# A change to a kernel

A Trainium2 kernel in Tile for eight cores. Each change is traced through the code before it is run; then its result is given, and at the end why.

## The inputs

From the reference program:

~~~python
kernel_name = 'mk_seq_postln_d1_jaxref_r4_1a34f2'
~~~

The reference program's inputs, by name, type and shape, before any split over the cores:

~~~text
L0_attn_x: bfloat16 [4, 1024, 256]
L0_attn_Wq: bfloat16 [256, 256]
L0_attn_Wk: bfloat16 [256, 256]
L0_attn_Wv: bfloat16 [256, 256]
L0_attn_Wo: bfloat16 [256, 256]
L0_ffn_ln_w: bfloat16 [256]
L0_ffn_ln_b: bfloat16 [256]
L0_ffn_router_w: bfloat16 [256, 8]
L0_ffn_gate_w: bfloat16 [8, 256, 512]
L0_ffn_up_w: bfloat16 [8, 256, 512]
L0_ffn_down_w: bfloat16 [8, 512, 256]
L0_ffn_sh_gate: bfloat16 [256, 512]
L0_ffn_sh_up: bfloat16 [256, 512]
L0_ffn_sh_down: bfloat16 [512, 256]
~~~

## The kernel

This version passes the check below. Parts that the changes do not touch are left out, as marked.

~~~python
import numpy as np
import ml_dtypes
import concourse.bass as bass
import concourse.tile as tile
from concourse import mybir
DT = mybir.dt
F32, BF, F16, F32R, U32, I32 = DT.float32, DT.bfloat16, DT.float16, DT.float32r, DT.uint32, DT.int32
A = mybir.AluOpType
ACTF = mybir.ActivationFunctionType
AX = mybir.AxisListType
EPS = 1e-5
SAFE = 1e20
PAD = 70
ALLENG = mybir.ALL_ENGINES
SWAP = [(i + 16) % 32 for i in range(32)]
def input_shard_spec():
    return {"L0_attn_x": (("core_a", "core_b"), None, None)}
def _tables():
    inv = (1.0 / np.float32(10000.0) ** (np.arange(0, 16, 2, dtype=np.float32) / np.float32(16))).astype(np.float32)
    ang = (np.arange(1024, dtype=np.float32)[:, None] * inv[None, :]).astype(np.float32)
    ang = np.repeat(ang, 2, axis=-1)
    cs = np.concatenate([np.cos(ang), np.sin(ang)], axis=1).astype(np.float32).T
    tabk = np.ascontiguousarray(np.tile(cs, (4, 1)))
# ... lines 24 to 36 left out
def kernel(tc, ins, outs):
# ... lines 38 to 50 left out
    cf = np.concatenate([
        eye,
        np.tile(np.arange(8), (128, 1)),
        np.tile(64 * np.arange(8) + 64, (128, 1)),
        p + 128 * np.arange(8)[None, :],
        np.tile(8 + np.arange(7), (128, 1)),
        np.tile(64 * (1 + np.arange(7)), (128, 8)),
# ... lines 58 to 62 left out
    d_iota = nc.inline_tensor(np.tile(np.arange(960), (128, 1)).astype(np.float16), name="d_iota")
    h = nc.sync.partition_id() % 2
    x = ins["L0_attn_x"][0]
    ET = mybir.EngineType
    with (
        tc.sbuf_pool(name="w", bufs=1) as wp,
        tc.sbuf_pool(name="wk", bufs=2) as wk,
        tc.psum_pool(name="psS", bufs=3) as psS,
        tc.psum_pool(name="psO", bufs=1) as psO,
        tc.psum_pool(name="psM", bufs=1) as psM,
        nc.allow_non_contiguous_dma(reason="row layouts"),
        tc.manual_schedule(),
    ):
        cnt_ = [0]
        def nm(s):
            cnt_[0] += 1
            return f"{s}_{cnt_[0]}"
        def SB(dt=F32):
            return psS.tile([128, 2, 512 if dt == F32 else 1024], dt, name=nm("S"), tag="S")
        def OB(dt=F32):
            return psO.tile([128, 512 if dt == F32 else 1024], dt, name=nm("O"), tag="O")
        def MB(dt=F32):
            return psM.tile([128, 512 if dt == F32 else 1024], dt, name=nm("M"), tag="M")
        nc.scalar.preload_act_table_set("exp_and_others")
        srow = wp.tile([128, 512], F16, name="srow")
        warm = srow[:].bitcast(BF)
        nc.vector.memset(warm, 0.0)
        def heat(n, ps):
            for _ in range(n):
                nc.tensor.matmul(ps, lhsT=warm[:, 0:128], rhs=warm[:, 0:ps.shape[-1]], start=True, stop=True, skip_group_check=True)
        hb = OB()
        heat(PAD, hb[:, 0:8])
        heat(3, hb[:])
        wqk = wp.tile([128, 2, 2, 256], BF, name="wqk")
        ca = wp.tile([128, 384], BF, name="ca")
        ident, sel = ca[:, 0:128], ca[:, 128:384]
        xrow = wp.tile([128, 8, 256], BF, name="xrow")
        xown = wp.tile([128, 4, 1, 256], BF, name="xown")
        tabk = wp.tile([128, 1024], F32, name="tabk")
        tabq = wp.tile([128, 576], F32, name="tabq")
        mask = tabq[:, 256:320]
        wv = wp.tile([128, 2, 256], BF, name="wv")
        wo = wp.tile([128, 2, 256], BF, name="wo")
        xj = x.rearrange("(j p) d -> p j d", p=128)
        xo = x.rearrange("(t p two) d -> p t two d", p=128, two=2)
        nc.scalar.dma_start(out=ca[:], in_=d_ca[:, :])
        nc.sync.dma_start(out=wqk[:, 0], in_=ins["L0_attn_Wq"].rearrange("(t p) d -> p t d", p=128))
# ... lines 110 to 120 left out
        cft = wp.tile([128, cf.shape[1]], F32, name="cft")
# ... lines 122 to 124 left out
        mhalf, denrow, onecol = cft[:, 215:219], cft[:, 219:223], cft[:, 223:224]
        cbt = wp.tile([128, 256], BF, name="cbt")
        nc.sync.dma_start(out=cbt[:], in_=d_cb[:, :])
        trius, ones = cbt[:, 0:128], cbt[:, 128:256]
        lnrow = wp.tile([1, 512], BF, name="lnrow")
        nc.sync.dma_start(out=lnrow[:, 0:256], in_=ins["L0_ffn_ln_w"].rearrange("(o d) -> o d", o=1))
        nc.sync.dma_start(out=lnrow[:, 256:512], in_=ins["L0_ffn_ln_b"].rearrange("(o d) -> o d", o=1))
        lnc = wp.tile([128, 2, 2], BF, name="lnc")
        nc.sync.dma_start(out=lnc[:, 0], in_=ins["L0_ffn_ln_w"].rearrange("(t p) -> p t", p=128))
        nc.sync.dma_start(out=lnc[:, 1], in_=ins["L0_ffn_ln_b"].rearrange("(t p) -> p t", p=128))
        wrb = wp.tile([128, 2, 8], BF, name="wrb")
        nc.sync.dma_start(out=wrb[:], in_=ins["L0_ffn_router_w"].rearrange("(t p) e -> p t e", p=128))
        shg = wp.tile([128, 2, 2, 512], BF, name="shg")
        nc.sync.dma_start(out=shg[:, 0], in_=ins["L0_ffn_sh_gate"].rearrange("(t p) i -> p t i", p=128))
        nc.sync.dma_start(out=shg[:, 1], in_=ins["L0_ffn_sh_up"].rearrange("(t p) i -> p t i", p=128))
        shd = wp.tile([128, 4, 256], BF, name="shd")
        nc.sync.dma_start(out=shd[:], in_=ins["L0_ffn_sh_down"].rearrange("(t p) d -> p t d", p=128))
        wex = wp.tile([128, 8, 3072], BF, name="wex")
        for e in range(8):
            nc.sync.dma_start(out=wex[:, e, 0:1024].rearrange("p (t i) -> p t i", t=2), in_=ins["L0_ffn_gate_w"][e].rearrange("(t p) i -> p t i", p=128))
            nc.sync.dma_start(out=wex[:, e, 1024:2048].rearrange("p (t i) -> p t i", t=2), in_=ins["L0_ffn_up_w"][e].rearrange("(t p) i -> p t i", p=128))
            nc.sync.dma_start(out=wex[:, e, 2048:3072].rearrange("p (t i) -> p t i", t=4), in_=ins["L0_ffn_down_w"][e].rearrange("(t p) i -> p t i", p=128))
        wpad = wp.tile([128, 2, 2, 512], BF, name="wpad")
        wvT = wp.tile([128, 2, 256], BF, name="wvT")
        wopad = wp.tile([128, 2, 16, 32], BF, name="wopad")
        xT = wp.tile([128, 2, 1024], BF, name="xT")
        xoT = wp.tile([128, 2, 512], BF, name="xoT")
        k32 = wp.tile([128, 4, 512], F32, name="k32")
        k32r = wp.tile([128, 4, 1024], F32R, name="k32r")
        qall = wp.tile([128, 2, 4, 256], F32, name="qall")
        qf, qr = qall[:, 0], qall[:, 1].bitcast(F32R)
        v32 = wp.tile([128, 8, 16, 32], F32, name="v32")
        woT = wp.tile([128, 4, 256], F32, name="woT")
        woTr = wp.tile([128, 4, 256], F32R, name="woTr")
        lnwb = wp.tile([128, 512], F32, name="lnwb")
        lncf = wp.tile([128, 2, 2], F32, name="lncf")
        wr = wp.tile([128, 2, 8], F32, name="wr")
        aall = wp.tile([128, 2, 4, 256], F32, name="aall")
        attnT, attnR = aall[:, 0], aall[:, 1].bitcast(F32R)
        Pb = wp.tile([128, 3, 4, 512], F32, name="Pb")
        chk = wp.tile([128, 8], F32, name="chk")
        x1 = wp.tile([128, 4, 256], F32, name="x1")
        xs = wp.tile([128, 4, 256], BF, name="xs")
        xfTb = wqk[:].rearrange("p a b c -> p (a b c)").rearrange("p (t f) -> p t f", t=2)
        lg = wp.tile([128, 4, 8], F32, name="lg")
        m8 = wp.tile([128, 4, 8], F32, name="m8")
        i8 = wp.tile([128, 4, 8], U32, name="i8")
        idx = wp.tile([128, 4], F32, name="idx")
        ohb = wp.tile([128, 4, 8], BF, name="ohb")
        score = wp.tile([128, 4], F32, name="score")
        nc.gpsimd.memset(v32[:, :, :, 16:20], 0.0)
        nc.gpsimd.memset(v32[:, :, :, 20:32], 1.0)
        for g in range(4):
            nc.gpsimd.memset(v32[:, :, 4 * g:4 * g + 4, 16 + g:17 + g], 1.0)
        nc.gpsimd.memset(wopad[:], 0.0)
        def wprep(t):
            ps = SB()
            for w in range(2):
                for dh in range(2):
                    nc.tensor.matmul(ps[:, w, 256 * dh:256 * dh + 256], lhsT=wqk[:, w, t, 128 * dh:128 * dh + 128], rhs=sel, start=(dh == 0), stop=True, skip_group_check=True)
            return ps
        def wprep_out(t, ps):
            nc.vector.tensor_copy(wpad[:, 0, :, 256 * t:256 * t + 256], ps[:, 0, :].rearrange("p (a b) -> p a b", a=2))
            nc.scalar.copy(wpad[:, 1, :, 256 * t:256 * t + 256], ps[:, 1, :].rearrange("p (a b) -> p a b", a=2))
        def transp(src_blocks, ps):
            n = len(src_blocks)
            pv = ps[:, 0:256 * n].rearrange("p (a b) -> p a b", a=2)
            for dh in range(2):
                for i, s in enumerate(src_blocks):
                    nc.tensor.transpose(pv[:, dh, 128 * i:128 * i + 128], s[:, 128 * dh:128 * dh + 128], ident)
            return pv
        def vproj(j, ps):
            pv = ps[:].rearrange("p (j c) -> p j c", j=2)
            for jj in range(2):
                for dh in range(2):
                    nc.tensor.matmul(pv[:, jj, :], lhsT=xT[:, dh, 128 * (j + jj):128 * (j + jj) + 128], rhs=wvT[:, dh, :], start=(jj == 0 and dh == 0), stop=(dh == 1), skip_group_check=True)
            nc.scalar.copy(v32[:, j:j + 2, :, 0:16], pv.rearrange("p j (h c) -> p j h c", h=16))
        def proj(ps, w, g, src):
            for dh in range(2):
                nc.tensor.matmul(ps, lhsT=wpad[:, w, dh, 128 * g:128 * g + 128], rhs=src[:, dh, :], start=(dh == 0), stop=(dh == 1))
        def ropeq(ps, g, tab, dst):
            qt = wk.tile([128, 256], F32, name=nm("qt"), tag="y")
            qs = wk.tile([128, 256], F32, name=nm("qs"), tag="z")
            nc.vector.tensor_tensor(out=qt[:], in0=ps, in1=tab, op=A.mult)
            nc.vector.stream_shuffle(out=qs[:], in_=qt[:], mask=SWAP)
            nc.gpsimd.tensor_tensor(out=dst, in0=qt[:], in1=qs[:], op=A.add)
# ... lines 211 to 218 left out
        def qk0(g, pq, pk):
            proj(pq, 0, g, xoT[:, :, 0:256])
            proj(pk, 1, g, xT[:, :, 0:512])
# ... lines 222 to 228 left out
        qt0 = wk.tile([128, 256], F32, name=nm("qt"), tag="y")
        qs0 = wk.tile([128, 256], F32, name=nm("qs"), tag="z")
# ... lines 231 to 241 left out
        def st_pair(w, gs, src, tab, dst):
            S = {}
            def pe():
                S["ps"] = MB()
                for i, g in enumerate(gs):
                    proj2(S["ps"][:, 256 * i:256 * i + 256], w, g, src, i == 0)
            def post():
                for i, g in enumerate(gs):
                    ropeq(S["ps"][:, 256 * i:256 * i + 256], g, tab, dst[:, g, :])
            return (pe, post)
        def proj2(ps, w, g, src, first):
            for dh in range(2):
                nc.tensor.matmul(ps, lhsT=wpad[:, w, dh, 128 * g:128 * g + 128], rhs=src[:, dh, :], start=(first and dh == 0), stop=(dh == 1), skip_group_check=True)
        def st_k0(g, bank=MB):
            S = {}
            def pe():
                S["ps"] = bank()
                proj(S["ps"][:], 1, g, xT[:, :, 0:512])
            def post():
                nc.vector.tensor_tensor(out=k32[:, g, :], in0=S["ps"][:], in1=tabk[:, 0:512], op=A.mult)
            return (pe, post)
        def st_k(g):
            S = {}
            def pe():
                S["ps"] = MB()
                proj(S["ps"][:], 1, g, xT[:, :, 512:1024])
                nc.gpsimd.tensor_copy(k32r[:, g, 0:512], k32[:, g, :])
            def post():
                nc.vector.tensor_tensor(out=k32r[:, g, 512:1024], in0=S["ps"][:], in1=tabk[:, 512:1024], op=A.mult)
            return (pe, post)
        def st_v(j):
            S = {}
            def pe():
                S["ps"] = MB()
                pv = S["pv"] = S["ps"][:].rearrange("p (j c) -> p j c", j=2)
                for jj in range(2):
                    for dh in range(2):
                        nc.tensor.matmul(pv[:, jj, :], lhsT=xT[:, dh, 128 * (j + jj):128 * (j + jj) + 128], rhs=wvT[:, dh, :], start=(jj == 0 and dh == 0), stop=(dh == 1), skip_group_check=True)
            def post():
                nc.scalar.copy(v32[:, j:j + 2, :, 0:16], S["pv"].rearrange("p j (h c) -> p j h c", h=16))
            return (pe, post)
        def st_tr(dst, blocks, eng):
            S = {}
            def pe():
                S["pv"] = transp(blocks, MB(BF))
            def post():
                n = 64 * len(blocks)
                nc.scalar.copy(dst[:, :, 0:n], S["pv"][:, :, 0:n])
                nc.vector.tensor_copy(dst[:, :, n:2 * n], S["pv"][:, :, n:2 * n])
            return (pe, post)
        def st_wo():
            S = {}
            def pe():
                wf = wopad[:].rearrange("p t h c -> p t (h c)")
                ps = MB(BF)
                pv = S["pv"] = ps[:].rearrange("p (g c) -> p g c", g=4)
                for g in range(4):
                    for t in range(2):
                        nc.tensor.transpose(pv[:, g, 128 * t:128 * t + 128], wf[:, t, 128 * g:128 * g + 128], ident)
            def post():
                nc.scalar.copy(woT[:], S["pv"])
                nc.gpsimd.tensor_copy(woTr[:], woT[:])
            return (pe, post)
        def st_ln():
            S = {}
            def pe():
                S["ps"] = MB()
                nc.tensor.matmul(S["ps"][:], lhsT=ones[0:1, :], rhs=lnrow[:], start=True, stop=True)
            def post():
                nc.scalar.copy(lnwb[:], S["ps"][:])
                nc.vector.tensor_copy(lncf[:], lnc[:])
                nc.vector.tensor_copy(wr[:], wrb[:])
            return (pe, post)
        def post_steps(T, early, held=None):
            S = {}
            def hold(key, shape):
                if held is None or key not in held:
                    S[key] = wk.tile(shape, F32, name=nm(key), tag=key)
                else:
                    S[key] = held[key]
# ... lines 322 to 325 left out
            def wo_mm(gs):
                for g in gs:
                    nc.tensor.matmul(S["ps"][:, 0:256], lhsT=at[:, g, c:c + 128], rhs=wt[:, g, :], start=(g == 0), stop=(g == 3))
            def set_ps(ps):
                S["ps"] = ps
            def pe0():
                S["ps"] = bank()
                wo_mm([0, 1])
            def pe1():
                wo_mm([2, 3])
            def stats():
                hold("y", [128, 256])
                nc.vector.tensor_tensor(out=S["y"][:], in0=S["ps"][:, 0:256], in1=xown[:, T, 0, :], op=A.add)
                st = wk.tile([128, 6], F32, name=nm("st"), tag="st")
                hold("mv", [128, 2])
                nc.vector.bn_stats(out=st[:], in_=S["y"][:])
                nc.vector.bn_aggr(out=S["mv"][:], in_=st[:])
                vv = wk.tile([128, 2], F32, name=nm("vv"), tag="vv")
                nc.vector.tensor_scalar(vv[:, 0:1], S["mv"][:, 1:2], 1.0 + EPS, EPS * EPS, op0=A.mult, op1=A.add)
                nc.vector.tensor_scalar(vv[:, 1:2], S["mv"][:, 1:2], EPS, None, op0=A.add)
                hold("rs", [128, 2])
                nc.gpsimd.tensor_tensor(out=S["rs"][:], in0=vv[:], in1=mhalf[:, 0:2], op=A.pow)
            def zed():
                S["z"] = wk.tile([128, 256], F32, name=nm("z"), tag="z")
                nc.vector.tensor_scalar(S["z"][:], S["y"][:], S["mv"][:, 0:1], S["rs"][:, 0:1], op0=A.subtract, op1=A.mult)
            def x1f():
                nc.vector.tensor_scalar(x1[:, T, :], S["y"][:], S["mv"][:, 0:1], S["rs"][:, 1:2], op0=A.subtract, op1=A.mult)
            def xfrow():
                S["xf"] = wk.tile([128, 256], F32, name=nm("xf"), tag="xf")
                nc.gpsimd.tensor_tensor(out=S["xf"][:], in0=S["z"][:], in1=lnwb[:, 0:256], op=A.mult)
                nc.gpsimd.tensor_tensor(out=S["xf"][:], in0=S["xf"][:], in1=lnwb[:, 256:512], op=A.add)
            def pe_tr():
                S["pt"] = bank()
                for dh in range(2):
                    nc.tensor.transpose(S["pt"][:, 128 * dh:128 * dh + 128], S["z"][:, 128 * dh:128 * dh + 128], identf)
            def xft():
                S["xfT"] = wk.tile([128, 256], F32, name=nm("xfT"), tag="xfT")[:].rearrange("p (a b) -> p a b", a=2)
                for dh in range(2):
                    if early or dh == 1:
                        nc.vector.tensor_scalar(S["xfT"][:, dh, :], S["pt"][:, 128 * dh:128 * dh + 128], lncf[:, 0, dh:dh + 1], lncf[:, 1, dh:dh + 1], op0=A.mult, op1=A.add)
                    else:
                        nc.scalar.activation(S["xfT"][:, dh, :], S["pt"][:, 128 * dh:128 * dh + 128], ACTF.Identity, scale=lncf[:, 0, dh:dh + 1], bias=lncf[:, 1, dh:dh + 1])
            def xfb():
                (nc.gpsimd.tensor_copy if early else nc.scalar.copy)(xfTb[:, :, 128 * T:128 * T + 128], S["xfT"])
            def pe_lg():
                S["pl"] = bank()
                for dh in range(2):
                    nc.tensor.matmul(S["pl"][:, 0:8], lhsT=S["xfT"][:, dh, :], rhs=wr[:, dh, :], start=(dh == 0), stop=(dh == 1))
            def pick():
                nc.vector.tensor_copy(lg[:, T, :], S["pl"][:, 0:8])
                nc.vector.max(out=m8[:, T, :], in_=lg[:, T, :])
                nc.vector.max_index(out=i8[:, T, :], in_max=m8[:, T, :], in_values=lg[:, T, :])
                nc.vector.tensor_copy(idx[:, T:T + 1], i8[:, T, 0:1])
                nc.vector.tensor_scalar(ohb[:, T, :], iotae, idx[:, T:T + 1], None, op0=A.is_equal)
            def scoring():
                nc.scalar.activation(score[:, T:T + 1], m8[:, T, 0:1], ACTF.Tanh, scale=0.5)
                nc.gpsimd.tensor_scalar(score[:, T:T + 1], score[:, T:T + 1], 0.5, 0.5, op0=A.mult, op1=A.add)
                nc.gpsimd.tensor_scalar(xs[:, T, :], S["xf"][:], score[:, T:T + 1], None, op0=A.mult)
            return dict(S=S, set=set_ps, pe0=pe0, pe1=pe1, stats=stats, zed=zed, x1=x1f, xfrow=xfrow, pe_tr=pe_tr, xft=xft, xfb=xfb, pe_lg=pe_lg, pick=pick, scoring=scoring)
        mid = xrow[:].rearrange("p j d -> p (j d)").rearrange("p (t f) -> p t f", t=4)
        def shared_gu(half, i2):
            ps = SB()
            for i in range(2):
                it = 2 * i2 + i
                for gu in range(2):
                    for dh in range(2):
                        nc.tensor.matmul(ps[:, i, 256 * gu:256 * gu + 256], lhsT=shg[:, gu, dh, 128 * it:128 * it + 128], rhs=xfTb[:, dh, 256 * half:256 * half + 256], start=(gu == 0 and dh == 0), stop=(dh == 1), skip_group_check=True)
            return ps
        def shared_silu(ps):
            sg = wk.tile([128, 512], F32, name=nm("sgb"), tag="sg")
            nc.scalar.activation(sg[:].rearrange("p (a b) -> p a b", a=2), ps[:, :, 0:256], ACTF.Silu)
            return sg
        def shared_mul(half, i2, ps, sg):
            nc.vector.tensor_tensor(out=mid[:, 2 * i2:2 * i2 + 2, 256 * half:256 * half + 256], in0=ps[:, :, 256:512], in1=sg[:].rearrange("p (a b) -> p a b", a=2), op=A.mult)
        def norm_early(T):
            sl = attnT[:, :, 128 * T:128 * T + 128]
            den = wk.tile([128, 256], F32, name=nm("dene"), tag="den")[:, 0:128]
            rec = wk.tile([128, 256], F32, name=nm("rece"), tag="rec")[:, 0:128]
            rb = wk.tile([128, 512], F32, name=nm("rb"), tag="sg")
            def a():
                nc.vector.tensor_reduce(out=den, in_=sl.rearrange("p g q -> p q g"), axis=AX.X, op=A.add)
                nc.vector.reciprocal(out=rec, in_=den)
            def b():
                for g in range(4):
                    nc.vector.stream_shuffle(out=rb[:, 128 * g:128 * g + 128], in_=rec, mask=[16 + g] * 32)
                nc.gpsimd.tensor_tensor(out=sl, in0=sl, in1=rb[:].rearrange("p (g q) -> p g q", g=4), op=A.mult)
                junk = wk.tile([128, 256], BF, name=nm("jke"), tag="jk", bufs=1)
                nc.vector.scalar_tensor_tensor(junk[:, 0:128], den, 1e-3, rec, op0=A.mult, op1=A.add, accum_out=chk[:, T:T + 1])
            return a, b
        def pieces(q0, q1, js):
            r = []
            for j in js:
                a = max(q0, 64 * j)
                r.append((j, a, q1 - a))
            return r
# ... lines 421 to 426 left out
        def emit_qk(u):
            U = units[u]
            Sa, Sb = SB(), SB()
            U["S"] = (Sa, Sb)
            off = 0
            for i, (j, a, w) in enumerate(U["pcs"]):
                for hh in range(4):
                    r = slice(32 * hh, 32 * hh + 32)
                    if U["ti"] == 2:
                        l, rr = k32r[r, U["g"], 128 * j:128 * j + 128], qr[r, U["g"], a - 256:a - 256 + w]
                    else:
                        l, rr = k32[r, U["g"], 128 * j:128 * j + 128], qf[r, U["g"], a:a + w]
                    nc.tensor.matmul((Sa, Sb)[hh // 2][:, hh % 2, off:off + w], lhsT=l, rhs=rr, start=(i == 0), stop=True, skip_group_check=True)
                off += w
            U["w"] = off
        def emit_exp(u):
            U = units[u]
            P = U["P"] = Pb[:, u % 3]
            for i in range(2):
                nc.scalar.activation(P[:, 2 * i:2 * i + 2, 0:U["w"]], U["S"][i][:, :, 0:U["w"]], ACTF.Exp, scale=0.25)
        def emit_mask(u):
            U = units[u]
            P = U["P"]
# ... lines 450 to 467 left out
        def norm_late_a():
            late["den"] = wk.tile([128, 256], F32, name=nm("denl"), tag="den")
            late["rec"] = wk.tile([128, 256], F32, name=nm("recl"), tag="rec")
            nc.gpsimd.tensor_tensor(out=late["den"][:], in0=osbs[0][:], in1=osbs[1][:], op=A.add)
            nc.vector.scalar_tensor_tensor(late["den"][:], osbs[2][:], 1e-30, late["den"][:], op0=A.add, op1=A.add)
        def norm_late_b():
            nc.vector.reciprocal(out=late["rec"][:], in_=late["den"][:])
        def norm_late_c():
            rb = wk.tile([128, 512], F32, name=nm("rbl"), tag="sg")
            rb2 = wk.tile([128, 512], F32, name=nm("rbl"), tag="sg")
            for g in range(3):
                r = (rb[:, 0:256], rb[:, 256:512], rb2[:, 0:256])[g]
                nc.vector.stream_shuffle(out=r, in_=late["rec"][:], mask=[16 + g] * 32)
                nc.gpsimd.tensor_tensor(out=attnR[:, g, :], in0=osbs[g][:], in1=r, op=A.mult)
            junk = wk.tile([128, 256], BF, name=nm("jk"), tag="jk", bufs=1)
            nc.vector.scalar_tensor_tensor(junk[:], late["den"][:], 1e-3, late["rec"][:], op0=A.mult, op1=A.add, accum_out=chk[:, 2:3])
        def emit_pv(u):
            U = units[u]
            if U["first"]:
                Ocur["O"] = OB()
            O = Ocur["O"]
# ... lines 489 to 497 left out
            def drain_early():
                nc.scalar.copy(attnT[:, g, U["q0"]:U["q1"]], O[:, 0:128])
            def drain():
                osb = wk.tile([128, 256], F32, name=nm("osb"), tag="osb", bufs=3) if g < 3 else wk.tile([128, 256], F32, name=nm("osb"), tag="xfT")
                nc.scalar.copy(osb[:], O[:, 0:256])
                osbs.append(osb)
            return drain_early if U["ti"] < 2 else drain
        nc.gpsimd.tensor_copy(wopad[:, :, :, 0:16], wo[:].rearrange("p t (h c) -> p t h c", h=16))
        def seq(*fs):
            def f():
                for g in fs:
                    if g is not None:
                        g()
            return f
# ... lines 512 to 543 left out
        def exact_attention():
            scr = Pb[:].rearrange("p a b c -> p (a b c)")
            Sx, PTx, nb = scr[:, 0:1024], scr[:, 1024:2048], scr[:, 2048:2944].bitcast(BF)
            kx, mx, nmx, ox, den, rec = scr[:, 2944:3968], scr[:, 3968:3969], scr[:, 3969:3970], scr[:, 3976:4104], scr[:, 4104:4232], scr[:, 4232:4360]
            qx, vx = scr[:, 4360:4488], scr[:, 4488:5512].rearrange("p (j h c) -> p j h c", j=8, h=4)
            pm = MB()
            nc.vector.memset(nb[:, 0:768], 0.0)
            nc.vector.memset(nb[:, 768:1792], -1e30)
            nc.vector.memset(nb[64:128, 768:896], 0.0)
            for k in range(2):
                r = slice(64 * k, 64 * k + 64)
                nc.tensor.matmul(pm[r, 0:128], lhsT=mask, rhs=identf, start=True, stop=True, skip_group_check=True)
                nc.vector.tensor_scalar(nb[r, 768 + 128 * k:896 + 128 * k], pm[r, 0:128], 1.0, 1e30, op0=A.subtract, op1=A.mult)
            with tc.For_i(0, 4) as t:
                with tc.For_i(0, 4) as g:
                    Ox = OB()
                    own = (slice(None), bass.ds(t // 2, 1), bass.ds(g, 1), bass.ds((t % 2) * 128, 128))
                    nc.vector.tensor_copy(qx, qall[own].rearrange("p a b c -> p (a b c)"))
                    nc.scalar.copy(kx, k32r[:, bass.ds(g, 1), :].bitcast(F32).rearrange("p a b -> p (a b)"))
                    nc.gpsimd.tensor_copy(vx, v32[:, :, bass.ds(4 * g, 4), :])
                    for hh in range(4):
                        r = slice(32 * hh, 32 * hh + 32)
                        ps = SB()
                        for b in range(2):
                            nc.tensor.matmul(ps[:, b, :], lhsT=qx[r, :], rhs=kx[r, 512 * b:512 * b + 512], start=True, stop=True)
                        nc.vector.tensor_tensor(out=Sx, in0=ps[:].rearrange("p a b -> p (a b)"), in1=nb[:, bass.ds(768 - 256 * t, 1024)], op=A.add)
                        nc.vector.tensor_reduce(out=mx, in_=Sx, axis=AX.X, op=A.max)
                        nc.vector.tensor_scalar(nmx, mx, -0.25, None, op0=A.mult)
                        nc.scalar.activation(Sx, Sx, ACTF.Exp, bias=nmx, scale=0.25)
                        pt = SB()[:].rearrange("p a b -> p (a b)")
                        for j in range(8):
                            nc.tensor.transpose(pt[:, 128 * j:128 * j + 128], Sx[:, 128 * j:128 * j + 128], identf)
                        nc.vector.tensor_copy(PTx, pt)
                        for j in range(8):
                            nc.tensor.matmul(Ox[r, 0:128], lhsT=vx[:, j, hh, :], rhs=PTx[:, 128 * j:128 * j + 128], start=(j == 0), stop=(j == 7), skip_group_check=True)
                    nc.scalar.copy(ox, Ox[:, 0:128])
                    nc.vector.stream_shuffle(out=den, in_=ox, mask=[20] * 32)
                    nc.vector.reciprocal(out=rec, in_=den)
                    nc.vector.tensor_tensor(out=aall[own].rearrange("p a b c -> p (a b c)").bitcast(F32R), in0=ox, in1=rec, op=A.mult)
            for T in range(4):
                q = post_steps(T, False, (p3 if T == 3 else p2)["S"])
                for f in ("pe0", "pe1", "stats", "zed", "x1", "xfrow", "pe_tr", "xft", "xfb", "pe_lg", "pick", "scoring"):
                    q[f]()
            for i2 in range(2):
                pg = shared_gu(0, i2)
                shared_mul(0, i2, pg, shared_silu(pg))
        NU = len(units)
        late_at = {NU - 3: norm_late_a, NU - 2: norm_late_b, NU - 1: norm_late_c}
        emit_qk(0)
        pre = [st_pair(0, (2, 3), xoT[:, :, 0:256], tabq[:, 0:256], qf), st_k0(2, OB)]
        for f in pre:
            f[0]()
# ... lines 596 to 626 left out
        shA = [shared_gu(0, 0), shared_gu(0, 1)]
# ... lines 628 to 633 left out
        den = wk.tile([128, 256], F32, name=nm("den"), tag="den")
        rec = wk.tile([128, 256], F32, name=nm("rec"), tag="rec")
        nc.vector.stream_shuffle(out=den[:], in_=osb[:], mask=[19] * 32)
        sga = []
# ... lines 638 to 652 left out
        junk = wk.tile([128, 256], BF, name=nm("jk"), tag="jk", bufs=1)
        nc.vector.scalar_tensor_tensor(junk[:], den[:], 1e-3, rec[:], op0=A.mult, op1=A.add, accum_out=chk[:, 3:4])
        okn = wk.tile([128, 4], F32, name="okn")
        okc = wk.tile([128, 1], F32, name="okc")
# ... lines 657 to 660 left out
        flag = wp.tile([1, 1], I32, name="flag")
        nc.scalar.copy(flag[:], ya[0:1, 0, 256:257])
        heat(2, OB()[:])
        p3["pe_tr"](), p3["xft"]()
        p2["pe_lg"]()
# ... lines 666 to 668 left out
        p3["xfrow"](), p3["xfb"]()
        p3["pick"]()
        p2["scoring"](), p3["scoring"]()
        shared_mul(0, 1, shA[1], sga[1])
        nok = nc.values_load(flag[0:1, 0:1], engines=ALLENG, min_val=0, max_val=60)
        with tc.If(nok < 60, preferred_fallthrough_block=False):
            exact_attention()
        shB = [shared_gu(1, 0)]
        sgs = [shared_silu(shB[0])]
        ps = MB()
        for T in range(4):
            for t in range(T + 1):
                nc.tensor.matmul(ps[:, 8 * T:8 * T + 8], lhsT=(trius if t == T else ones), rhs=ohb[:, t, :], start=(T == 0 and t == 0), stop=(t == T), skip_group_check=True)
        for t in range(4):
            nc.tensor.matmul(ps[:, 32:40], lhsT=ones, rhs=ohb[:, t, :], start=False, stop=(t == 3), skip_group_check=True)
        shB.append(shared_gu(1, 1))
        sgs.append(shared_silu(shB[1]))
        rank = ps[:, 0:32]
        cnt = ps[:, 32:40]
        nv = wp.tile([128, 8, 7], F32, name="nv")
        nc.vector.tensor_tensor(out=nv[:], in0=cnt[:, :, None].to_broadcast([128, 8, 7]), in1=thr, op=A.is_gt)
        nov = wk.tile([128, 8], F32, name="nov")
        nc.vector.tensor_reduce(out=nov[:], in_=nv[:], axis=AX.X, op=A.add)
        cum = wp.tile([128, 9], F32, name="cum")
        nc.gpsimd.memset(cum[:, 0:1], 8.0)
        nc.vector.tensor_tensor_scan(out=cum[:, 1:9], data0=ones[:, 0:8], data1=nov[:], initial=8.0, op0=A.mult, op1=A.add)
        adj = wk.tile([128, 8], F32, name="adj")
        nc.vector.scalar_tensor_tensor(adj[:], cum[:, 0:8], 64.0, e64p, op0=A.mult, op1=A.subtract)
        sl = wp.tile([128, 4, 8], F32, name="sl")
        slf = sl[:].rearrange("p t e -> p (t e)")
        nc.vector.scalar_tensor_tensor(sl[:], rank.rearrange("p (t e) -> p t e", t=4), 64.0, adj[:, None, :].to_broadcast([128, 4, 8]), op0=A.is_ge, op1=A.mult)
        nc.vector.tensor_tensor(out=slf, in0=slf, in1=rank, op=A.add)
        nc.vector.tensor_tensor(out=sl[:], in0=sl[:], in1=ohb[:], op=A.mult)
        sl1 = wk.tile([128, 4], F32, name="sl1")
        nc.vector.tensor_reduce(out=sl1[:], in_=sl[:], axis=AX.X, op=A.add)
        slot = wk.tile([128, 4], F32, name="slot")
        nc.vector.scalar_tensor_tensor(slot[:], idx[:], 64.0, sl1[:], op0=A.mult, op1=A.add)
        ovw = wp.tile([1, 7, 8], F32, name="ovw")
        nc.vector.tensor_tensor(out=ovw[:], in0=cum[0:1, None, 0:8].to_broadcast([1, 7, 8]), in1=ovid[0:1, :, None].to_broadcast([1, 7, 8]), op=A.is_le)
        ove = wk.tile([1, 7], F32, name="ove")
        ovi = wk.tile([1, 7], I32, name="ovi")
        kb = k32r[:].bitcast(BF).rearrange("p g f -> p (g f)")
        Pd = kb[:, 0:3840].rearrange("p (t f) -> p t f", t=4)
        xsT = xT
        for T in range(4):
            nc.vector.tensor_scalar(Pd[:, T, :], iota, slot[:, T:T + 1], None, op0=A.is_equal)
        nc.vector.tensor_reduce(out=ove[:], in_=ovw[:], axis=AX.X, op=A.add)
        nc.vector.tensor_scalar(ovi[:], ove[:], -1.0, None, op0=A.add)
        vb = v32[:].bitcast(BF).rearrange("p j h c -> p (j h c)")
        pb = Pb[:].bitcast(BF).rearrange("p a b c -> p (a b c)")
        wov = [pb[:, 3072 * k:3072 * k + 3072] for k in range(4)] + [vb[:, 3072 * k:3072 * k + 3072] for k in range(2)] + [kb[:, 4096:7168]]
        for k in range(7):
            if k >= 4:
                r = nc.gpsimd.value_load(ovi[0:1, k:k + 1], min_val=0, max_val=7)
                nc.gpsimd.tensor_copy(wov[k], wex[:, bass.ds(r, 1), :].rearrange("p o f -> p (o f)"))
            else:
                r = nc.sync.value_load(ovi[0:1, k:k + 1], min_val=0, max_val=7)
                nc.sync.dma_start(out=wov[k], in_=wex[:, bass.ds(r, 1), :].rearrange("p o f -> p (o f)"))
        pdS = SB()
        pds = [pdS[:, 0, 0:480], pdS[:, 1, 0:480], OB()[:, 0:480], MB()[:, 0:480]]
        heat(2, pds[0])
        for T in range(4):
            for c in range(2):
                for dh in range(2):
                    nc.tensor.matmul(pds[2 * c + dh], lhsT=xs[:, T, 128 * dh:128 * dh + 128], rhs=Pd[:, T, 480 * c:480 * c + 480], start=(T == 0), stop=(T == 3))
        for i2 in range(2):
            shared_mul(1, i2, shB[i2], sgs[i2])
        for c in range(2):
            nc.scalar.copy(xsT[:, 0, 480 * c:480 * c + 480], pds[2 * c])
            nc.vector.tensor_copy(xsT[:, 1, 480 * c:480 * c + 480], pds[2 * c + 1])
        p2["x1"](), p3["x1"]()
        PT = qall[:].bitcast(BF).rearrange("p a g f -> p (a g f)")
        PTs = [PT[:, 512 * s:512 * s + 512] for s in range(8)]
        accs = []
        def shared_down():
            for T in range(4):
                for it in range(4):
                    nc.tensor.matmul(accs[T], lhsT=mid[:, it, 128 * T:128 * T + 128], rhs=shd[:, it, :], start=(T % 2 == 0 and it == 0), stop=False, skip_group_check=True)
# ... lines 747 to 750 left out
        def gate_up(w2):
            nw = 2 if w2 < 7 else 1
            ps = SB()
            for k in range(nw):
                w = 2 * w2 + k
                for gu in range(2):
                    for it in range(4):
                        for dh in range(2):
                            o = 1024 * gu + 512 * dh + 128 * it
                            nc.tensor.matmul(ps[:, gu, 256 * k + 64 * it:256 * k + 64 * it + 64], lhsT=wts[w][:, o:o + 128], rhs=xsT[:, dh, 64 * w:64 * w + 64], start=(k == 0 and it == 0 and dh == 0), stop=(dh == 1), skip_group_check=True)
            n = 256 * nw
            sg = wk.tile([128, 512], F32, name=nm("sgx"), tag="sg")
            nc.scalar.activation(sg[:, 0:n], ps[:, 0, 0:n], ACTF.Silu)
            md = wk.tile([128, 512], BF, name=nm("md"), tag="md")
            nc.vector.tensor_tensor(out=md[:, 0:n], in0=ps[:, 1, 0:n], in1=sg[:, 0:n], op=A.mult)
            mds[w2] = md
        def down(w2):
            nw = 2 if w2 < 7 else 1
            md = mds[w2]
            psy = OB() if w2 % 2 else MB()
            for it in range(4):
                for k in range(nw):
                    nc.tensor.matmul(psy[64 * k:64 * k + 64, 0:256], lhsT=md[:, 256 * k + 64 * it:256 * k + 64 * it + 64], rhs=wts[2 * w2 + k][:, 2048 + 256 * it:2048 + 256 * it + 256], start=(it == 0), stop=(it == 3), skip_group_check=True)
            nc.scalar.copy(ys[0:64 * nw, w2, :], psy[0:64 * nw, 0:256])
            nc.vector.tensor_scalar(PTs[w2], srow[:], slotid[:, w2:w2 + 1], None, op0=A.is_equal)
        def comb(w2, Ts=range(4)):
            for T in Ts:
                nc.tensor.matmul(accs[T], lhsT=PTs[w2][:, 128 * T:128 * T + 128], rhs=ys[:, w2, :], start=False, stop=(w2 == 7), skip_group_check=True)
        gate_up(0)
        psr = OB()
        for T in range(4):
            nc.tensor.matmul(psr[:, 128 * T:128 * T + 128], lhsT=slot[:, T:T + 1].to_broadcast([128, 128]), rhs=identf, start=(T == 0), stop=True, skip_group_check=True)
        nc.scalar.copy(srow[:], psr[:])
        gate_up(1)
        acc = SB()
        accs += [acc[:, T // 2, 256 * (T % 2):256 * (T % 2) + 256] for T in range(4)]
        shared_down()
        down(0)
        for w2 in range(2, 8):
            gate_up(w2)
            down(w2 - 1)
            comb(w2 - 2)
        down(7)
        for T in range(4):
            comb(6, [T])
            comb(7, [T])
        res = wpad[:, 0].rearrange("p a (t f) -> p (a t) f", f=256)
        every = kb.rearrange("p (t r f) -> p t r f", t=4, r=8)
        ov = [out[b].rearrange("(t p two) d -> p t two d", p=128, two=2) for b in range(4)]
        with tc.collective(replica_groups=[list(range(8))], shared_outs=[every], sems=4) as cc:
            fin = {}
            def fin_a(T):
                y = attnT[:, T, :]
                nc.vector.scalar_tensor_tensor(y, x1[:, T, :], 2.0, accs[T], op0=A.mult, op1=A.add)
                st = wk.tile([128, 6], F32, name=nm("sto"), tag="st")
                mv = wk.tile([128, 2], F32, name=nm("mvo"), tag=f"mvo{T}")
                nc.vector.bn_stats(out=st[:], in_=y)
                nc.vector.bn_aggr(out=mv[:], in_=st[:])
                rs = wk.tile([128, 1], F32, name=nm("rso"), tag=f"rso{T}")
                nc.vector.tensor_scalar(rs[:], mv[:, 1:2], EPS, None, op0=A.add)
                nc.gpsimd.tensor_tensor(out=rs[:], in0=rs[:], in1=mhalf[:, 0:1], op=A.pow)
                fin[T] = (y, mv, rs)
            def fin_b(T):
                y, mv, rs = fin[T]
                nc.vector.tensor_scalar(res[:, T, :], y, mv[:, 0:1], rs[:], op0=A.subtract, op1=A.mult)
                cc.remote_dma_broadcast_einops(every[:, T], res[:, T, :], remote_sem=cc.sems[T], repeat="R p f -> S p R f")
            fin_a(0)
            for T in range(1, 4):
                fin_a(T)
                fin_b(T - 1)
            fin_b(3)
            for T in range(4):
                cc.wait_inc(cc.sems[T], 16, acquire=[every[:, T]])
                for b in range(4):
                    (nc.sync if b % 2 else nc.scalar).dma_start(out=ov[b][:, T], in_=every[:, T, 2 * b:2 * b + 2, :])
~~~

## The check

Each version is built for the chip and then run in the instruction-level simulator with its race detector on. The run must end, and the outputs must be finite and agree with the reference within bounds. A version can fail by a data race, a semaphore race, a deadlock, NaN or inf, wrong values, a read of memory that it has not written, or a refusal by the build. The simulator fills memory that was never written with NaN and refuses most reads of bytes that still belong to an earlier tile. Tile gives a tile its slot at its first write; tiles of one tag take their slots in the order in which the code first writes them, while other ready work may be reordered; a deadlock over slots is found when the kernel is built.

## Change 1, to the kernel above

~~~diff
--- before.py
+++ after.py
@@ -1,8 +1,11 @@
+from contextlib import ExitStack
 import numpy as np
 import ml_dtypes
 import concourse.bass as bass
 import concourse.tile as tile
 from concourse import mybir
+from concourse.libnrt import PhysicalAddress
+from concourse.replica_groups import get_dma_mask_from_physical, logical_to_physical_core_id
 DT = mybir.dt
 F32, BF, F16, F32R, U32, I32 = DT.float32, DT.bfloat16, DT.float16, DT.float32r, DT.uint32, DT.int32
 A = mybir.AluOpType
@@ -72,6 +75,7 @@
         tc.psum_pool(name="psM", bufs=1) as psM,
         nc.allow_non_contiguous_dma(reason="row layouts"),
         tc.manual_schedule(),
+        ExitStack() as stack,
     ):
         cnt_ = [0]
         def nm(s):
@@ -93,7 +97,9 @@
         hb = OB()
         heat(PAD, hb[:, 0:8])
         heat(3, hb[:])
-        wqk = wp.tile([128, 2, 2, 256], BF, name="wqk")
+        wx = wp.tile([128, 2048], BF, name="wx")
+        wqk = wx[:, 0:1024].rearrange("p (a b c) -> p a b c", a=2, b=2)
+        xoT = wx[:, 1024:2048].rearrange("p (t f) -> p t f", t=2)
         ca = wp.tile([128, 384], BF, name="ca")
         ident, sel = ca[:, 0:128], ca[:, 128:384]
         xrow = wp.tile([128, 8, 256], BF, name="xrow")
@@ -148,7 +154,6 @@
         wvT = wp.tile([128, 2, 256], BF, name="wvT")
         wopad = wp.tile([128, 2, 16, 32], BF, name="wopad")
         xT = wp.tile([128, 2, 1024], BF, name="xT")
-        xoT = wp.tile([128, 2, 512], BF, name="xoT")
         k32 = wp.tile([128, 4, 512], F32, name="k32")
         k32r = wp.tile([128, 4, 1024], F32R, name="k32r")
         qall = wp.tile([128, 2, 4, 256], F32, name="qall")
@@ -165,7 +170,7 @@
         chk = wp.tile([128, 8], F32, name="chk")
         x1 = wp.tile([128, 4, 256], F32, name="x1")
         xs = wp.tile([128, 4, 256], BF, name="xs")
-        xfTb = wqk[:].rearrange("p a b c -> p (a b c)").rearrange("p (t f) -> p t f", t=2)
+        xfTb = wx[:, 0:1024].rearrange("p (t f) -> p t f", t=2)
         lg = wp.tile([128, 4, 8], F32, name="lg")
         m8 = wp.tile([128, 4, 8], F32, name="m8")
         i8 = wp.tile([128, 4, 8], U32, name="i8")
@@ -383,16 +388,16 @@
                 nc.gpsimd.tensor_scalar(xs[:, T, :], S["xf"][:], score[:, T:T + 1], None, op0=A.mult)
             return dict(S=S, set=set_ps, pe0=pe0, pe1=pe1, stats=stats, zed=zed, x1=x1f, xfrow=xfrow, pe_tr=pe_tr, xft=xft, xfb=xfb, pe_lg=pe_lg, pick=pick, scoring=scoring)
         mid = xrow[:].rearrange("p j d -> p (j d)").rearrange("p (t f) -> p t f", t=4)
-        def shared_gu(half, i2):
-            ps = SB()
+        def shared_gu(half, i2, ps=None):
+            ps = SB() if ps is None else ps
             for i in range(2):
                 it = 2 * i2 + i
                 for gu in range(2):
                     for dh in range(2):
                         nc.tensor.matmul(ps[:, i, 256 * gu:256 * gu + 256], lhsT=shg[:, gu, dh, 128 * it:128 * it + 128], rhs=xfTb[:, dh, 256 * half:256 * half + 256], start=(gu == 0 and dh == 0), stop=(dh == 1), skip_group_check=True)
             return ps
-        def shared_silu(ps):
-            sg = wk.tile([128, 512], F32, name=nm("sgb"), tag="sg")
+        def shared_silu(ps, sg=None):
+            sg = wk.tile([128, 512], F32, name=nm("sgb"), tag="sg") if sg is None else sg
             nc.scalar.activation(sg[:].rearrange("p (a b) -> p a b", a=2), ps[:, :, 0:256], ACTF.Silu)
             return sg
         def shared_mul(half, i2, ps, sg):
@@ -554,23 +559,21 @@
                 r = slice(64 * k, 64 * k + 64)
                 nc.tensor.matmul(pm[r, 0:128], lhsT=mask, rhs=identf, start=True, stop=True, skip_group_check=True)
                 nc.vector.tensor_scalar(nb[r, 768 + 128 * k:896 + 128 * k], pm[r, 0:128], 1.0, 1e30, op0=A.subtract, op1=A.mult)
+            ps, pt, Ox = SB(), SB()[:].rearrange("p a b -> p (a b)"), OB()
             with tc.For_i(0, 4) as t:
                 with tc.For_i(0, 4) as g:
-                    Ox = OB()
                     own = (slice(None), bass.ds(t // 2, 1), bass.ds(g, 1), bass.ds((t % 2) * 128, 128))
                     nc.vector.tensor_copy(qx, qall[own].rearrange("p a b c -> p (a b c)"))
                     nc.scalar.copy(kx, k32r[:, bass.ds(g, 1), :].bitcast(F32).rearrange("p a b -> p (a b)"))
                     nc.gpsimd.tensor_copy(vx, v32[:, :, bass.ds(4 * g, 4), :])
                     for hh in range(4):
                         r = slice(32 * hh, 32 * hh + 32)
-                        ps = SB()
                         for b in range(2):
                             nc.tensor.matmul(ps[:, b, :], lhsT=qx[r, :], rhs=kx[r, 512 * b:512 * b + 512], start=True, stop=True)
                         nc.vector.tensor_tensor(out=Sx, in0=ps[:].rearrange("p a b -> p (a b)"), in1=nb[:, bass.ds(768 - 256 * t, 1024)], op=A.add)
                         nc.vector.tensor_reduce(out=mx, in_=Sx, axis=AX.X, op=A.max)
                         nc.vector.tensor_scalar(nmx, mx, -0.25, None, op0=A.mult)
                         nc.scalar.activation(Sx, Sx, ACTF.Exp, bias=nmx, scale=0.25)
-                        pt = SB()[:].rearrange("p a b -> p (a b)")
                         for j in range(8):
                             nc.tensor.transpose(pt[:, 128 * j:128 * j + 128], Sx[:, 128 * j:128 * j + 128], identf)
                         nc.vector.tensor_copy(PTx, pt)
@@ -585,8 +588,9 @@
                 for f in ("pe0", "pe1", "stats", "zed", "x1", "xfrow", "pe_tr", "xft", "xfb", "pe_lg", "pick", "scoring"):
                     q[f]()
             for i2 in range(2):
-                pg = shared_gu(0, i2)
-                shared_mul(0, i2, pg, shared_silu(pg))
+                shared_silu(shared_gu(0, i2, shA[1]), sga[1])
+                if i2 == 0:
+                    shared_mul(0, 0, shA[1], sga[1])
         NU = len(units)
         late_at = {NU - 3: norm_late_a, NU - 2: norm_late_b, NU - 1: norm_late_c}
         emit_qk(0)
@@ -669,20 +673,17 @@
         p3["xfrow"](), p3["xfb"]()
         p3["pick"]()
         p2["scoring"](), p3["scoring"]()
-        shared_mul(0, 1, shA[1], sga[1])
         nok = nc.values_load(flag[0:1, 0:1], engines=ALLENG, min_val=0, max_val=60)
         with tc.If(nok < 60, preferred_fallthrough_block=False):
             exact_attention()
-        shB = [shared_gu(1, 0)]
-        sgs = [shared_silu(shB[0])]
         ps = MB()
         for T in range(4):
             for t in range(T + 1):
                 nc.tensor.matmul(ps[:, 8 * T:8 * T + 8], lhsT=(trius if t == T else ones), rhs=ohb[:, t, :], start=(T == 0 and t == 0), stop=(t == T), skip_group_check=True)
         for t in range(4):
             nc.tensor.matmul(ps[:, 32:40], lhsT=ones, rhs=ohb[:, t, :], start=False, stop=(t == 3), skip_group_check=True)
-        shB.append(shared_gu(1, 1))
-        sgs.append(shared_silu(shB[1]))
+        shB = [shared_gu(1, 0), shared_gu(1, 1)]
+        sgs = [shared_silu(v) for v in shB]
         rank = ps[:, 0:32]
         cnt = ps[:, 32:40]
         nv = wp.tile([128, 8, 7], F32, name="nv")
@@ -694,6 +695,7 @@
         nc.vector.tensor_tensor_scan(out=cum[:, 1:9], data0=ones[:, 0:8], data1=nov[:], initial=8.0, op0=A.mult, op1=A.add)
         adj = wk.tile([128, 8], F32, name="adj")
         nc.vector.scalar_tensor_tensor(adj[:], cum[:, 0:8], 64.0, e64p, op0=A.mult, op1=A.subtract)
+        shared_mul(0, 1, shA[1], sga[1])
         sl = wp.tile([128, 4, 8], F32, name="sl")
         slf = sl[:].rearrange("p t e -> p (t e)")
         nc.vector.scalar_tensor_tensor(sl[:], rank.rearrange("p (t e) -> p t e", t=4), 64.0, adj[:, None, :].to_broadcast([128, 4, 8]), op0=A.is_ge, op1=A.mult)
@@ -717,6 +719,7 @@
         vb = v32[:].bitcast(BF).rearrange("p j h c -> p (j h c)")
         pb = Pb[:].bitcast(BF).rearrange("p a b c -> p (a b c)")
         wov = [pb[:, 3072 * k:3072 * k + 3072] for k in range(4)] + [vb[:, 3072 * k:3072 * k + 3072] for k in range(2)] + [kb[:, 4096:7168]]
+        nc.gpsimd.memset(kb[:, 3840:4096], 0.0)
         for k in range(7):
             if k >= 4:
                 r = nc.gpsimd.value_load(ovi[0:1, k:k + 1], min_val=0, max_val=7)
@@ -724,6 +727,7 @@
             else:
                 r = nc.sync.value_load(ovi[0:1, k:k + 1], min_val=0, max_val=7)
                 nc.sync.dma_start(out=wov[k], in_=wex[:, bass.ds(r, 1), :].rearrange("p o f -> p (o f)"))
+        every = [v.rearrange("p (r f) -> p r f", r=8) for v in (kb[:, 0:2048], kb[:, 2048:4096], xrow[:].rearrange("p j d -> p (j d)"), wx[:])]
         pdS = SB()
         pds = [pdS[:, 0, 0:480], pdS[:, 1, 0:480], OB()[:, 0:480], MB()[:, 0:480]]
         heat(2, pds[0])
@@ -785,41 +789,57 @@
         acc = SB()
         accs += [acc[:, T // 2, 256 * (T % 2):256 * (T % 2) + 256] for T in range(4)]
         shared_down()
+        cc = stack.enter_context(tc.collective(replica_groups=[list(range(8))], shared_outs=every, sems=8))
         down(0)
         for w2 in range(2, 8):
             gate_up(w2)
             down(w2 - 1)
             comb(w2 - 2)
         down(7)
+        comb(6)
+        res = wpad[:, 0].rearrange("p a (t f) -> p (a t) f", f=256)
+        ov = [out[:, 256 * T:256 * T + 256, :].rearrange("b (p two) d -> p b (two d)", two=2) for T in range(4)]
+        fin = {}
+        def fin_a(T):
+            y = attnT[:, T, :]
+            nc.vector.scalar_tensor_tensor(y, x1[:, T, :], 2.0, accs[T], op0=A.mult, op1=A.add)
+            st = wk.tile([128, 6], F32, name=nm("sto"), tag="st")
+            mv = wk.tile([128, 2], F32, name=nm("mvo"), tag=f"mvo{T}")
+            nc.vector.bn_stats(out=st[:], in_=y)
+            nc.vector.bn_aggr(out=mv[:], in_=st[:])
+            rs = wk.tile([128, 1], F32, name=nm("rso"), tag=f"rso{T}")
+            nc.vector.tensor_scalar(rs[:], mv[:, 1:2], EPS, None, op0=A.add)
+            nc.gpsimd.tensor_tensor(out=rs[:], in0=rs[:], in1=mhalf[:, 0:1], op=A.pow)
+            fin[T] = (y, mv, rs)
+        def fin_b(T):
+            y, mv, rs = fin[T]
+            nc.vector.tensor_scalar(res[:, T, :], y, mv[:, 0:1], rs[:], op0=A.subtract, op1=A.mult)
+        def chip(arm):
+            first = arm.logical - arm.logical % 8
+            cores = [logical_to_physical_core_id(first + k, arm.node_id_4, trn_type="TRN2") for k in range(8)]
+            return cores, [get_dma_mask_from_physical(c, cores[0]) for c in cores]
+        def send(T):
+            for arm in tc.SwitchCoreId([ET.Pool], n=256):
+                r = arm.logical % 8
+                cores, masks = chip(arm)
+                to = PhysicalAddress.from_phys(cores[0], node_id=arm.node_id_4)
+                cc.remote_dma(every[T][:, r], res[:, T, :], remote_sem=cc.sems[T], local_sem=cc.sems[4 + T], pid=to.pnc, routing_id=to.rid, dma_engine_mask=masks[r])
+        def finish():
+            for arm in tc.SwitchCoreId([ET.Pool, ET.SP, ET.Activation], n=256):
+                r = arm.logical % 8
+                masks = chip(arm)[1]
+                for T in range(4):
+                    cc.wait_inc(cc.sems[4 + T], masks[r].bit_count(), acquire_for_writing=[res[:, T, :]])
+                    if r == 0:
+                        cc.wait_inc(cc.sems[T], sum(m.bit_count() for m in masks), acquire=[every[T]])
+                        for k in range(2):
+                            (nc.sync if k else nc.scalar).dma_start(out=ov[T][:, 2 * k:2 * k + 2], in_=every[T][:, 4 * k:4 * k + 4, :].rearrange("p (b two) d -> p b (two d)", b=2))
         for T in range(4):
-            comb(6, [T])
             comb(7, [T])
-        res = wpad[:, 0].rearrange("p a (t f) -> p (a t) f", f=256)
-        every = kb.rearrange("p (t r f) -> p t r f", t=4, r=8)
-        ov = [out[b].rearrange("(t p two) d -> p t two d", p=128, two=2) for b in range(4)]
-        with tc.collective(replica_groups=[list(range(8))], shared_outs=[every], sems=4) as cc:
-            fin = {}
-            def fin_a(T):
-                y = attnT[:, T, :]
-                nc.vector.scalar_tensor_tensor(y, x1[:, T, :], 2.0, accs[T], op0=A.mult, op1=A.add)
-                st = wk.tile([128, 6], F32, name=nm("sto"), tag="st")
-                mv = wk.tile([128, 2], F32, name=nm("mvo"), tag=f"mvo{T}")
-                nc.vector.bn_stats(out=st[:], in_=y)
-                nc.vector.bn_aggr(out=mv[:], in_=st[:])
-                rs = wk.tile([128, 1], F32, name=nm("rso"), tag=f"rso{T}")
-                nc.vector.tensor_scalar(rs[:], mv[:, 1:2], EPS, None, op0=A.add)
-                nc.gpsimd.tensor_tensor(out=rs[:], in0=rs[:], in1=mhalf[:, 0:1], op=A.pow)
-                fin[T] = (y, mv, rs)
-            def fin_b(T):
-                y, mv, rs = fin[T]
-                nc.vector.tensor_scalar(res[:, T, :], y, mv[:, 0:1], rs[:], op0=A.subtract, op1=A.mult)
-                cc.remote_dma_broadcast_einops(every[:, T], res[:, T, :], remote_sem=cc.sems[T], repeat="R p f -> S p R f")
-            fin_a(0)
-            for T in range(1, 4):
-                fin_a(T)
+            fin_a(T)
+            if T:
                 fin_b(T - 1)
-            fin_b(3)
-            for T in range(4):
-                cc.wait_inc(cc.sems[T], 16, acquire=[every[:, T]])
-                for b in range(4):
-                    (nc.sync if b % 2 else nc.scalar).dma_start(out=ov[b][:, T], in_=every[:, T, 2 * b:2 * b + 2, :])
+                send(T - 1)
+        fin_b(3)
+        send(3)
+        finish()
~~~

### Trace

1. Hunks, in order.
- Imports `ExitStack`, `PhysicalAddress`, `get_dma_mask_from_physical`, `logical_to_physical_core_id`; `ExitStack() as stack` joins the `with` last.
- `wqk` and `xoT` become halves of one tile `wx` [128, 2048] BF; `xfTb` is its first half.
- `shared_gu` and `shared_silu` take optional tiles.
- `exact_attention`: `ps, pt, Ox` move above both loops; its end reuses `shA[1]` and `sga[1]`.
- `shared_mul(0, 1, ...)` moves from before the `If` to after `adj`; both `shared_gu(1, *)` follow the rank matmuls.
- `nc.gpsimd.memset(kb[:, 3840:4096], 0.0)` is added; `every` becomes four views over `kb`, `xrow`, `wx`.
- The collective opens after `shared_down()`, with 8 semaphores; `comb(6)` runs for all T first; broadcast becomes `cc.remote_dma` to core 0; only `r == 0` stores `out`.

2. Views of `wx`. `wqk` covers columns 0..1023 as 2×2×256 = 1024; `xoT` covers 1024..2047 as 2×512. The old tiles were 2048 bytes each per partition and the new one is 4096, so nothing grows. `xfTb` needs 2×512 = 1024 elements, the same bytes as `wqk`, as before. It does not touch `xoT`. Uses such as `wqk[:, w, t, ...]` and `xoT[:, :, 0:256]` index correctly shaped views. The DMA and `st_tr` copies that fill them keep their indices.

3. S slots in `exact_attention`. The tag has three slots of two banks. `shA[1]` now lives across the `If`, because its later reader is the moved multiply. `ps` and `pt` take the other two, provided `shA[0]` and `ya` are finished; some of their lines are left out, but `flag` is copied from `ya` before the branch. Does `post_steps` need a fourth S tile? Its bank definition is left out, yet it indexes `S["ps"][:, 0:256]` and `S["pt"][:, 128 * dh:...]` as two dimensions. Those fit O or M tiles, and an S tile has three. `Ox` takes O, and `pm` takes M and ends before the later steps.

4. Hoisted tiles in the loops. Trip t=0, g=0, hh=0: both `ps[:, b, :]` are written with `start=True`, DVE reads them into `Sx`, PE transposes into `pt`, DVE copies `PTx`, then PE writes `Ox[0:32]`. At hh=3 it is rows 96..127, then `ox` copies all 128. Next g overwrites `Ox` after that read, and t=3, g=3 does the same. Tracked read and write edges within a body order reuse, and each loop back edge is a full barrier. No stale accumulation occurs, since j=0 starts each group.

5. Reuse of `shA[1]`. With the branch taken, i2=0 rewrites `shA[1]`, fills `sga[1]`, and multiplies into the first half of `mid`. Trip i2=1 rewrites both tiles with the second pair. The multiply after the branch then produces `mid[:, 2:4, 0:256]`. With the branch not taken, the tiles still hold the earlier `shared_gu(0,1)`. Both paths give the old values.

6. Slots of `sg`: two. Before the branch `sga[0]` and `sga[1]` occupy them. `sgs[0]` takes the first. `sgs[1]` needs the second, whose final reader, `shared_mul(0, 1, ...)`, is written later in the code. Can that be a cycle? The ACT queue waits there. DVE has ahead of the multiply `nv`, `nov`, the scan into `cum`, and `adj`. `nv` needs `cnt`, written by PE before `shared_gu(1, *)`; the scan needs `nov`, while `adj` also takes `cum[:, 0:1]` from Pool's memset. None needs an ACT result after `sgs[0]`. The multiply itself needs `sga[1]`, already written. Other ready work may be scheduled while a slot is awaited, so DVE reaches the multiply and releases it.

7. S after the branch: `shA[1]`, `shB[0]`, `shB[1]` fill all three. `pdS` needs `shA[1]` freed by that same multiply, which precedes every `Pd` comparison. PE waits at `heat(2, pds[0])` for DVE, and DVE needs nothing from PE beyond rank and counts. `gate_up(0)` follows the two `shared_mul(1, i2, ...)` that free `shB`.

8. The memset covers bytes past `Pd` (4×960 = 3840) and before `wov[6]` (from 4096). Those are old `k32r` bytes whose PE and branch readers precede it and are tracked. Pool writes SBUF, which is legal.

9. Landing zones. `every[0]`, `every[1]` cover kb 0..4095: last reader is the `pds` matmuls. `every[2]` is `mid`: last reader is `shared_down()`. `every[3]` is `wx`: last reader is `shared_gu(1,1)`. All come before `tc.collective(...)` in the code. `wov[6]` at 4096..7167 stays outside, although `wts` is used later. After opening, no local line writes these zones.

10. The tail. `comb(7, [0])` precedes `fin_a(0)`; `comb(7, [1])` writes the same bank that `fin_a(0)` reads. The Trainium skill makes a collision of two engines on one bank × quadrant an error; here the pair shares the tile `acc`, and same-bank pairs of two engines within a tensor are serialized. `accs` is complete for T once comb 0..7 are added. `res[:, T, :]` is written by `fin_b` before `send(T)` reads it.

11. Shapes at the store. `every[T][:, 4k:4k+4, :]` becomes [128, 2, 512]; `ov[T][:, 2k:2k+2]` is [128, 2, 512]. Slot r = 2b + two goes to row 256T + 2p + two of batch b, the old mapping. Both are HWDGE plain copies in one dtype, as before.

12. Semaphores. Each T has its own arrival semaphore and local one, so no two transfers share a count: 4 + 4 = 8. Core 0 waits for `sum(m.bit_count() for m in masks)`, and each sender for its own mask. The passing version waited 16 for eight senders, which fits two engines each; the mask values are not printed. Cores other than 0 receive nothing and call no `wait_inc` on `sems[T]`. The stack is entered last, so the collective closes before the schedule.

13. Output on seven cores. Only `r == 0` stores. Which copies the check compares is not printed; nothing printed shows another core's copy being read.

14. Weighing. No certain fault is found. The riskiest new access is the write into `mid` and `wx` by peers, closed by the collective opening after `shared_down()`. The `sgs[1]` slot wait is closed by DVE's independence from ACT. Remaining doubt lies in the hand-built remote transfer and the single storing core. The forecast is a pass.

Verdict before the run: it passes the check (chance of passing: 64 in 100).

### Result

The version passed the check.

## Why change 1 passed

A near version deadlocked:

~~~text
concourse.bass_interp.DeadlockException: Deadlock detected!
Tile S_174_1381 (needed by I-1353, BassTileLoopBlock from kernel.py::557) is waiting for a slot of tag 'S' of pool 'psS' (bufs=3); only 1 of that tag's slots is held (by S_142_1211), but this control-flow block can't start until as many are free as its body uses.
If the tiles on a line above must be live at the same time, raise bufs= for their tag or give some of them another tag.
Core 0, ins I-1486, InstMatmult from kernel.py::328 deadlocked waiting for instruction I-1484, InstTensorTensor from kernel.py::582 to complete in instruction I-1486
[cut]
~~~

From that version to this one (the hunks that bear on the fault; 11 others are left out):

~~~diff
--- before.py
+++ after.py
@@ -555,7 +560,7 @@
                 nc.tensor.matmul(pm[r, 0:128], lhsT=mask, rhs=identf, start=True, stop=True, skip_group_check=True)
                 nc.vector.tensor_scalar(nb[r, 768 + 128 * k:896 + 128 * k], pm[r, 0:128], 1.0, 1e30, op0=A.subtract, op1=A.mult)
+            ps, pt, Ox = SB(), SB()[:].rearrange("p a b -> p (a b)"), OB()
             with tc.For_i(0, 4) as t:
                 with tc.For_i(0, 4) as g:
-                    Ox = OB()
                     own = (slice(None), bass.ds(t // 2, 1), bass.ds(g, 1), bass.ds((t % 2) * 128, 128))
                     nc.vector.tensor_copy(qx, qall[own].rearrange("p a b c -> p (a b c)"))
@@ -564,5 +569,4 @@
                     for hh in range(4):
                         r = slice(32 * hh, 32 * hh + 32)
-                        ps = SB()
                         for b in range(2):
                             nc.tensor.matmul(ps[:, b, :], lhsT=qx[r, :], rhs=kx[r, 512 * b:512 * b + 512], start=True, stop=True)
@@ -571,5 +575,4 @@
                         nc.vector.tensor_scalar(nmx, mx, -0.25, None, op0=A.mult)
                         nc.scalar.activation(Sx, Sx, ACTF.Exp, bias=nmx, scale=0.25)
-                        pt = SB()[:].rearrange("p a b -> p (a b)")
                         for j in range(8):
                             nc.tensor.transpose(pt[:, 128 * j:128 * j + 128], Sx[:, 128 * j:128 * j + 128], identf)
~~~

The easiest place to break is the S tag across the `If`. It has three slots, and `shA[1]` holds one: its later reader, `shared_mul(0, 1, shA[1], sga[1])`, now stands after `adj`.

`ps, pt, Ox = SB(), SB()[:].rearrange("p a b -> p (a b)"), OB()` keeps this right. It makes each tile once for all trips, so the loop bodies use two S tiles, and with `shA[1]` these make three.

In the near version each `hh` trip called `SB()` for `ps` and for `pt`, eight tiles in the four unrolled trips. The message gives the rule: a control-flow block "can't start until as many are free as its body uses". One slot was held by S_142_1211, likely `shA[1]`, so two were free. The body's need is not printed; it must exceed two, likely all three. The slot is still held there, so the reader that would free it likely comes after the branch, as in this version, and the loop never starts. I-1486, likely a `wo_mm` matmul, then waits for I-1484, likely the loop's final `tensor_tensor` into `aall[own]`.

In the kernel before the change, `shared_mul(0, 1, ...)` stood before the `If`, so `shA[1]` was finished by then.

Tile found this over slots, so no program reached a chip.

The trace in hindsight. Step 3 decided it: `shA[1]`, `ps` and `pt` fill the three S slots. It did not state the message's block rule, and step 14 ranked the peers' writes as riskier than these slots.

Step 5 is false in "multiplies into the first half of `mid`": `shared_mul(0, 0, ...)` writes `mid[:, 0:2, 0:256]`, 512 of 2048 elements, a quarter. Step 12 is false in "no two transfers share a count": on core 0 the sends of all eight cores for one T count on the same `cc.sems[T]`, which is why the total there is the sum over the masks.

Steps 3 and 6 rest partly on left-out lines: the bank choice in `post_steps`, and who holds the `sg` slots. Step 12 left the mask values open, and step 13 which core's output is compared; the result settles both for the check.

To carry over. When a tile's last reader is moved past a branch that contains loops, count that held slot against the slots that the tiles first written in each loop body use from the same tag, because a loop block starts only when as many slots are free as those tiles use.
